# A change to a kernel

A Trainium2 kernel in Tile for eight cores. Each change is traced through the code before it is run; then its result is given, and at the end why.

## The inputs

From the reference program:

~~~python
kernel_name = 'mk_adj_preln_d1_adj_512_981dc4'
_drawn_inputs = setup_float32
def setup_float32(seed: int = 0):
    np.random.seed(seed)
    _w = jnp.asarray
    def _rec_inputs():
        import jax
        import jax.numpy as jnp
        _gk = jax.random.key(0)
        x = 7.22e-05 + 1 * jax.random.normal(jax.random.fold_in(_gk, 1), (16, 1024, 512), jnp.float32)
        _a = jax.random.bernoulli(jax.random.fold_in(_gk, 2), 0.00390625, (16, 1024, 1024))
        _a = jnp.logical_or(_a, jnp.swapaxes(_a, -1, -2))
        _a = jnp.logical_or(_a, jnp.eye(1024, dtype=bool))
        _af = _a.astype(jnp.float32)
        _af = _af * jax.random.uniform(jax.random.fold_in(_gk, 3), (16, 1024, 1024), jnp.float32, 0.05, 1)
        adj = _af
        return x, adj
    x, adj = _rec_inputs()
    def _L0_gnn_setup():
        import jax, jax.numpy as jnp
        import numpy as np
        B, N, D = (8, 2048, 512)
        key = jax.random.key(0)
        ks = jax.random.split(key, 8)
        scale = 0.5 / np.sqrt(D)
        x = jax.random.normal(ks[0], (B, N, D), dtype=jnp.float32)
        adj = jax.random.uniform(ks[1], (B, N, N), dtype=jnp.float32)
        Wq_w = jax.random.normal(ks[2], (D, D), dtype=jnp.float32) * scale
        Wk_w = jax.random.normal(ks[3], (D, D), dtype=jnp.float32) * scale
        Wv_w = jax.random.normal(ks[4], (D, D), dtype=jnp.float32) * scale
        Wq_b = jnp.zeros((D,), dtype=jnp.float32)
        Wk_b = jnp.zeros((D,), dtype=jnp.float32)
        Wv_b = jnp.zeros((D,), dtype=jnp.float32)
        return {'x': x, 'adj': adj, 'Wq_w': Wq_w, 'Wq_b': Wq_b, 'Wk_w': Wk_w, 'Wk_b': Wk_b, 'Wv_w': Wv_w, 'Wv_b': Wv_b}
    _L0_gnn_all = _L0_gnn_setup()
    _L0_gnn_in = {k: v for k, v in _L0_gnn_all.items() if k in ('Wq_w', 'Wq_b', 'Wk_w', 'Wk_b', 'Wv_w', 'Wv_b', )}
    del _L0_gnn_all
    return {
        "x": x,
        "adj": adj,
        "L0_gnn_Wq_w": _L0_gnn_in["Wq_w"],
        "L0_gnn_Wq_b": _L0_gnn_in["Wq_b"],
        "L0_gnn_Wk_w": _L0_gnn_in["Wk_w"],
        "L0_gnn_Wk_b": _L0_gnn_in["Wk_b"],
        "L0_gnn_Wv_w": _L0_gnn_in["Wv_w"],
        "L0_gnn_Wv_b": _L0_gnn_in["Wv_b"],
    }
def setup_float32(seed=0):
    import zlib
    import numpy as np
    out = dict(_drawn_inputs(seed))
    spreads = {'L0_gnn_Wq_b': (0.0, 0.1), 'L0_gnn_Wk_b': (0.0, 0.1), 'L0_gnn_Wv_b': (0.0, 0.1)}
    factors = {}
    for name, (base, spread) in spreads.items():
        noise = np.random.default_rng([zlib.crc32(name.encode()), seed]).standard_normal(out[name].shape)
        drawn = base * np.exp(spread * noise) if base else spread * noise
        out[name] = jnp.asarray(drawn.astype(out[name].dtype))
    for name, factor in factors.items():
        out[name] = (out[name] * factor).astype(out[name].dtype)
    return out
def setup_inputs():
    return {k: jnp.asarray(v).astype(jnp.bfloat16) for k, v in setup_float32(0).items()}
~~~

## The kernel

This version passes the check below.

~~~python
from concourse import mybir, bass
from concourse.libnrt import ArmIdentity
from concourse.kernels.custom_comms.operand import get_peer_info
from concourse.masks import make_identity
BF = mybir.dt.bfloat16
F32 = mybir.dt.float32
ALU = mybir.AluOpType
AF = mybir.ActivationFunctionType
ET = mybir.EngineType
N, D, EPS = 1024, 512, 1e-5
P = "L0_gnn_"
ALL = [list(range(8))]
def input_shard_spec():
    s = ("core_a", "core_b", "hbm")
    return {"x": (s, None, None), "adj": (s, None, None), P + "Wv_w": (s, None)}
def kernel(tc, ins, outs):
    nc = tc.nc
    x, adj, out = ins["x"], ins["adj"], outs[0]
    ov = out.rearrange("(r b) (t p) d -> r b t p d", r=8, p=128)
    pa = {}
    for k in range(128):
        a = ArmIdentity(k, n=128)
        pa[a.logical] = a.pa
    with (
        tc.tile_pool(name="const", bufs=1) as const,
        tc.tile_pool(name="recvp", bufs=1) as recvp,
        tc.tile_pool(name="work", bufs=2) as work,
        tc.tile_pool(name="small", bufs=4) as small,
        tc.tile_pool(name="psmm", bufs=4, space=bass.MemoryType.PSUM) as psmm,
        tc.tile_pool(name="psu", bufs=2, space=bass.MemoryType.PSUM) as psu,
        tc.tile_pool(name="psr", bufs=2, space=bass.MemoryType.PSUM) as psr,
    ):
        hrT = const.tile([128, 4, 4, 2, 4, 32], BF, name="hrT")
        warm = hrT[:].rearrange("p e c u a s -> p (e c u a s)")[:, 0:512]
        nc.vector.memset(warm, 0.0)
        ident = const.tile([128, 128], BF, name="ident")
        make_identity(nc, ident[:])
        epst = const.tile([128, 1], F32, name="epst")
        nc.vector.memset(epst[:], EPS)
        mhalf = const.tile([128, 8], F32, name="mhalf")
        nc.vector.memset(mhalf[:], -0.5)
        wq = const.tile([128, 4, D], BF, name="wq")
        wk = const.tile([128, 4, D], BF, name="wk")
        wv = const.tile([64, D], BF, name="wv")
        wvm = const.tile([128, 4, 64], BF, name="wvm")
        bq = const.tile([128, 4], BF, name="bq")
        bv = const.tile([128, D], BF, name="bv")
        x0p = [const.tile([128, 2, D], BF, name=f"x0p{g}") for g in range(4)]
        x1 = const.tile([128, 8, D], BF, name="x1")
        a4 = [[const.tile([128, 16, 256], BF, name=f"a4_{b}_{h}") for h in range(2)] for b in range(2)]
        recv = [recvp.tile([128, 7, D], BF, name=f"recv{k}") for k in range(8)]
        PAIRS = ((0, 1), (2, 3), (4, 5), (6, 7))
        def xt(b, t):
            if b == 1:
                return x1[:, t, :]
            g = next(g for g in range(4) if t in PAIRS[g])
            return x0p[g][:, PAIRS[g].index(t), :]
        xv = x.rearrange("b (t p) d -> b p t d", p=128)
        def load_x0(g):
            t = PAIRS[g][0]
            nc.sync.dma_start(x0p[g][:], xv[0, :, t:t + 2, :])
        def load_a(b, h):
            for q in range(4):
                src = adj[b, h * 512:(h + 1) * 512, q * 256:(q + 1) * 256].rearrange("(p r) c -> r p c", r=32)
                nc.sync.dma_start(a4[b][h][q * 32:(q + 1) * 32], src)
        wqv = ins[P + "Wq_w"].rearrange("(c p) d -> p c d", p=128)
        wkv = ins[P + "Wk_w"].rearrange("(c p) d -> p c d", p=128)
        load_x0(0)
        for c in range(4):
            if c == 1:
                load_x0(1)
            nc.sync.dma_start(wq[:, c, :], wqv[:, c, :])
            nc.sync.dma_start(wk[:, c, :], wkv[:, c, :])
            if c == 1:
                nc.sync.dma_start(bq[:], ins[P + "Wq_b"].rearrange("(c p) -> p c", p=128))
        nc.sync.dma_start(wv[:], ins[P + "Wv_w"][:, :])
        load_x0(2)
        load_x0(3)
        load_a(0, 0)
        nc.sync.dma_start(bv[:], ins[P + "Wv_b"][None, :].to_broadcast([128, D]))
        nc.sync.dma_start(x1[:], xv[1])
        load_a(0, 1)
        load_a(1, 0)
        load_a(1, 1)
        m = const.tile([128, 4, D], BF, name="m")
        wvt = const.tile([128, 8, 256], BF, name="wvt")
        cb = const.tile([128, 4], F32, name="cb")
        mv0 = [const.tile([128, 2, 2], F32, name=f"mv0_{g}") for g in range(4)]
        rs0 = [const.tile([128, 2], F32, name=f"rs0_{g}") for g in range(4)]
        mv1 = const.tile([128, 8, 2], F32, name="mv1")
        rs1 = const.tile([128, 8], F32, name="rs1")
        nb1 = const.tile([128, 8], F32, name="nb1")
        hT = [const.tile([128, 4, N], BF, name=f"hT{b}") for b in range(2)]
        bgd = []
        def fill(n):
            for _ in range(n):
                if bgd:
                    bgd.pop(0)()
        def dummies(n):
            ps = psu.tile([128, 512], F32, name="u")
            for _ in range(n):
                nc.tensor.matmul(ps[:], warm[:, 0:128], warm, start=True, stop=True)
        def bn0(st, g, k):
            nc.vector.bn_stats(st[:, k, :], x0p[g][:, k, :])
        def agg0(st, g):
            for k in range(2):
                nc.vector.bn_aggr(mv0[g][:, k, :], st[:, k, :])
        def sqrt0(g):
            nc.scalar.activation(rs0[g][:], mv0[g][:, :, 1], AF.Sqrt, bias=epst[:])
        def stats0(g):
            st = small.tile([128, 2, 6], F32, name="st")
            for k in range(2):
                bn0(st, g, k)
            agg0(st, g)
            sqrt0(g)
        def norm0(g):
            nc.vector.reciprocal(rs0[g][:], rs0[g][:])
            res = []
            for k in range(2):
                hn = small.tile([128, D], BF, name="hn")
                nc.vector.tensor_scalar(hn[:], x0p[g][:, k, :], mv0[g][:, k, 0:1], rs0[g][:, k:k + 1], ALU.subtract, ALU.mult)
                res.append(hn)
            return res
        def transpose_h(T, hn, dve=False, pool=None):
            hv = hT[0][:].rearrange("p c (t q s) -> p c t q s", t=8, q=4)
            ps = pool.tile([128, 4, 128], BF, name="mm" if pool is psmm else "rsum") if pool else psu.tile([128, 4, 128], BF, name="u")
            for c in range(4):
                nc.tensor.transpose(ps[:, c, :], hn[:, c * 128:(c + 1) * 128], ident[:])
            t0 = (T % 2) * 4
            dst = hv[:, :, t0:t0 + 4, T // 2, :]
            src = ps[:].rearrange("p c (t s) -> p c t s", t=4)
            if dve:
                nc.vector.tensor_scalar(dst, src, 0.0, None, ALU.max)
            else:
                nc.scalar.activation(dst, src, AF.Relu)
        def make_m(pss, ocs):
            for oc in ocs:
                for dc in range(4):
                    nc.tensor.matmul(pss[dc][:], wq[:, oc, dc * 128:(dc + 1) * 128], wk[:, oc, :], start=oc == 0, stop=oc == 3)
        def make_cb():
            ps = psr.tile([128, 4], F32, name="rsum")
            for ec in range(4):
                for oc in range(4):
                    nc.tensor.matmul(ps[:, ec:ec + 1], wk[:, oc, ec * 128:(ec + 1) * 128], bq[:, oc:oc + 1], start=oc == 0, stop=oc == 3)
            nc.scalar.copy(cb[:], ps[:])
        def make_wvt():
            ps = psu.tile([128, 4, 64], BF, name="u")
            for dc in range(4):
                nc.tensor.transpose(ps[:, dc, :], wv[:, dc * 128:(dc + 1) * 128], ident[0:64, 0:64])
            return ps
        def gather_wvt(ps):
            nc.vector.tensor_copy(wvm[:], ps[:])
            with tc.collective(replica_groups=ALL, shared_outs=[wvt[:]], sems=1, alternate_barrier_sems=True) as cc:
                cc.remote_dma_broadcast_einops(wvt[:], wvm[:].rearrange("p c o -> p (c o)"), remote_sem=cc.sems[0], repeat="R p f -> S p R f")
                cc.wait_inc(cc.sems[0], 16, acquire=[wvt[:]])
        def g_mm(b, ps, ec, i0, n):
            hv = hT[b][:].rearrange("p c (t q s) -> p c q t s", t=8, q=4)
            o = i0 % 512
            for dc in range(4):
                nc.tensor.matmul(ps[:, o:o + n], m[:, dc, ec * 128:(ec + 1) * 128], hv[:, dc, i0 // 256:(i0 + n) // 256],
                                 start=dc == 0, stop=dc == 3)
        def g_out(gT, ps, ec, ib):
            nc.scalar.activation(gT[:, ec, ib * 512:(ib + 1) * 512], ps[:], AF.Identity, bias=cb[:, ec:ec + 1])
        def make_g(b, gT, ib, nf=0, ecs=range(4)):
            for ec in ecs:
                ps = psmm.tile([128, 512], F32, name="mm")
                g_mm(b, ps, ec, ib * 512, 512)
                g_out(gT, ps, ec, ib)
                fill(nf)
        def make_v(b, v, ts, nf=0):
            for t in ts:
                ps = psmm.tile([128, D], F32, name="mm")
                for dc in range(4):
                    nc.tensor.matmul(ps[:], hT[b][:, dc, t * 128:(t + 1) * 128], wvt[:].rearrange("p r (c o) -> p c r o", c=4)[:, dc], start=dc == 0, stop=dc == 3)
                nc.scalar.copy(v[:, t, :].rearrange("p (h c) -> p h c", h=2)[:, :, 0:256], ps[:].rearrange("p (h c) -> p h c", h=2))
                fill(nf)
        def transpose_a(b, q):
            at = work.tile([128, 8, 256], BF, name="at", bufs=3)
            def one(t):
                src = a4[b][q // 2][:, (q % 2) * 8:(q % 2) * 8 + 8, t * 32:(t + 2) * 32].rearrange("p a (t s) -> p t a s", t=2)
                nc.vector.transpose(at[:, t:t + 2, :].rearrange("p t (a r) -> p t a r", r=32), src)
            for t in range(0, 8, 2):
                bgd.append(lambda t=t: one(t))
            return at
        def scores(b, gT, at, i0, n, nf=1, k=None):
            w = work.tile([128, 8, n], BF, name="w", bufs=3)
            k = k or 512 // n
            o = i0 % 256
            for t0 in range(0, 8, k):
                ps = psmm.tile([128, k, n], F32, name="mm")
                for t in range(k):
                    for dc in range(4):
                        nc.tensor.matmul(ps[:, t, :], hT[b][:, dc, (t0 + t) * 128:(t0 + t + 1) * 128], gT[:, dc, i0:i0 + n],
                                         start=dc == 0, stop=dc == 3)
                e = small.tile([128, k, n], BF, name="e", bufs=3)
                nc.scalar.activation(e[:], ps[:], AF.Exp)
                nc.vector.tensor_tensor(w[:, t0:t0 + k, :], e[:], at[:, t0:t0 + k, o:o + n], ALU.mult)
                fill(nf)
            return w
        ris = {}
        def attend_a(b, w, v, T, k=0, early=False):
            u = psu.tile([128, 257], F32, name="u")
            ri = small.tile([128, 1], F32, name="ri")
            ris[T] = ri
            if early:
                r = psmm.tile([128, 1], F32, name="mm")
            for t in range(8):
                if early and t == 6:
                    for z in range(8):
                        nc.tensor.matmul(r[:], w[:, z, :], v[:, z, 256:257], start=z == 0, stop=z == 7)
                    nc.vector.reciprocal(ri[:], r[:])
                n = 256 if early else 257
                nc.tensor.matmul(u[:, 0:n], w[:, t, k * 128:(k + 1) * 128], v[:, t, 0:n], start=t == 0, stop=t == 7)
            if not early:
                nc.vector.reciprocal(ri[:], u[:, 256:257])
            xo = xt(b, T)[:, 0:256]
            nc.vector.scalar_tensor_tensor(xo, u[:, 0:256], ri[:], xo, ALU.mult, ALU.add)
        def attend_b(b, w, v, T, k=0):
            u = psr.tile([128, 256], F32, name="rsum")
            for t in range(8):
                nc.tensor.matmul(u[:], w[:, t, k * 128:(k + 1) * 128], v[:, t, 258:514], start=t == 0, stop=t == 7)
            xo = xt(b, T)[:, 256:512]
            nc.vector.scalar_tensor_tensor(xo, u[:], ris[T][:], xo, ALU.mult, ALU.add)
        def attend(b, w, v, i0, nf=2):
            for k in range(2):
                attend_a(b, w, v, i0 // 128 + k, k)
                attend_b(b, w, v, i0 // 128 + k, k)
                fill(nf)
        def ln1():
            def st1(t):
                st = small.tile([128, 2, 6], F32, name="st")
                for k in range(2):
                    nc.vector.bn_stats(st[:, k, :], x1[:, t + k, :])
                for k in range(2):
                    nc.vector.bn_aggr(mv1[:, t + k, :], st[:, k, :])
            def rs():
                nc.gpsimd.tensor_scalar_add(rs1[:], mv1[:, :, 1], EPS)
                nc.gpsimd.tensor_tensor(rs1[:], rs1[:], mhalf[:], ALU.pow)
                nc.gpsimd.tensor_tensor(nb1[:], mv1[:, :, 0], rs1[:], ALU.mult)
                nc.gpsimd.tensor_scalar_mul(nb1[:], nb1[:], -1.0)
            for t in range(0, 8, 2):
                bgd.append(lambda t=t: st1(t))
            bgd.append(rs)
        def ln1b():
            held = {}
            def nr(t):
                hr = small.tile([128, D], BF, name="hn")
                nc.scalar.activation(hr[:], x1[:, t, :], AF.Relu, bias=nb1[:, t:t + 1], scale=rs1[:, t:t + 1])
                held[t] = hr
            def tr(t):
                nc.vector.transpose(hrT[:, :, :, t % 2, t // 2, :].rearrange("p e c s -> p c e s"),
                                    held.pop(t)[:].rearrange("p (c e s) -> p c e s", c=4, s=32))
            def step(t):
                if t < 8:
                    nr(t)
                    nc.gpsimd.tensor_tensor(x1[:, t, :], x1[:, t, :], bv[:], ALU.add)
                if t > 0:
                    tr(t - 1)
            for t in range(9):
                bgd.append(lambda t=t: step(t))
            bgd.append(shuffle)
        def shuffle():
            dst = hT[1][:].rearrange("p c (u q z) -> p (c u) q z", u=2, q=4)
            src = hrT[:].rearrange("p e c u a s -> p e (c u) (a s)")
            for q in range(4):
                for e in range(4):
                    nc.sync.dma_start(dst[e * 32:(e + 1) * 32, :, q, :], src[q * 32:(q + 1) * 32, e])
        def exchange(b, pieces):
            with tc.collective(replica_groups=ALL, sems=len(pieces), alternate_barrier_sems=True, shared_outs=[r[:] for r in recv]) as cc:
                for arm in tc.SwitchCoreId([ET.Pool, ET.SP], n=128):
                    rank = arm.logical % 8
                    base = arm.logical - rank
                    if rank == 0:
                        cc.wait_entry_barrier(synchronizes=[recv[0][:]])
                        tot = sum(bin(get_peer_info(pa[base + r], pa[base]).peer_dma_mask).count("1") for r in range(1, 8))
                        lag = {len(pieces) - 2: 2, len(pieces) - 1: 0} if len(pieces) > 8 else {}
                        own = list(pieces)
                        for s, (k, lo, hi) in enumerate(pieces):
                            for _ in range(lag.get(s, 1)):
                                ko, l, h = own.pop(0)
                                nc.sync.dma_start(ov[0, b, ko][:, l:h], xt(b, ko)[:, l:h])
                            cc.wait_inc(cc.sems[s], tot, acquire=[recv[k][:, :, lo:hi]])
                            nc.sync.dma_start(ov[1:8, b, k].rearrange("r p d -> p r d")[:, :, lo:hi], recv[k][:, :, lo:hi])
                    else:
                        to = get_peer_info(arm.pa, pa[base])
                        for s, (k, lo, hi) in enumerate(pieces):
                            cc.remote_dma(recv[k][:, rank - 1, lo:hi], xt(b, k)[:, lo:hi], remote_sem=cc.sems[s], pid=to.peer_pid,
                                          routing_id=to.peer_routing_id, dma_engine_mask=to.peer_dma_mask)
        def new_gv():
            v = work.tile([128, 8, 516], BF, name="v")
            nc.vector.memset(v[:, :, 256:258], 1.0)
            return work.tile([128, 4, N], BF, name="gT", bufs=1), v
        def add_bv0(g):
            for k in range(2):
                nc.gpsimd.tensor_tensor(x0p[g][:, k, :], x0p[g][:, k, :], bv[:], ALU.add)
        with tc.manual_schedule(engines={ET.PE, ET.DVE, ET.Activation, ET.Pool}):
            dums = small.tile([128, 1], F32, name="dums", bufs=1)
            nc.scalar.activation(dums[:], epst[:], AF.Sqrt)
            dummies(7)
            pss = []
            for dc in range(4):
                psm = psmm.tile([128, D], F32, name="mm")
                pss.append(psm)
            make_m(pss, (0, 1, 2))
            stats0(0)
            stats0(1)
            h = norm0(0) + norm0(1)
            transpose_h(0, h[0])
            transpose_h(1, h[1])
            transpose_h(2, h[2], True, psr)
            transpose_h(3, h[3], True, psr)
            make_m(pss, (3,))
            psw = make_wvt()
            st2 = small.tile([128, 2, 6], F32, name="st")
            bn0(st2, 2, 0)
            gather_wvt(psw)
            bn0(st2, 2, 1)
            agg0(st2, 2)
            for dc in range(4):
                nc.scalar.copy(m[:, dc, :], pss[dc][:])
            sqrt0(2)
            st3 = small.tile([128, 2, 6], F32, name="st")
            bn0(st3, 3, 0)
            h = norm0(2)
            bn0(st3, 3, 1)
            agg0(st3, 3)
            g0, v0 = new_gv()
            pg = []
            for ec in range(2):
                psg = psu.tile([128, 512], F32, name="u")
                pg.append(psg)
            hv = hT[0][:].rearrange("p c (t q s) -> p c q t s", t=8, q=4)
            for dc in range(4):
                for ec in range(2):
                    nc.tensor.matmul(pg[ec][:], m[:, dc, ec * 128:(ec + 1) * 128], hv[:, dc, 0:2], start=dc == 0, stop=dc == 3)
            make_cb()
            g_out(g0, pg[0], 0, 0)
            sqrt0(3)
            h += norm0(3)
            transpose_h(4, h[0], False, psmm)
            transpose_h(5, h[1], False, psmm)
            g_out(g0, pg[1], 1, 0)
            make_g(0, g0, 0, 0, (2, 3))
            transpose_h(6, h[2], True, psr)
            transpose_h(7, h[3], True, psr)
            dume = small.tile([128, 1], F32, name="dume", bufs=1)
            nc.scalar.activation(dume[:], epst[:], AF.Exp)
            ln1()
            at0 = transpose_a(0, 0)
            at1 = transpose_a(0, 1)
            pg = []
            for ec in range(2):
                psg = psu.tile([128, 512], F32, name="u")
                pg.append(psg)
                g_mm(0, psg, ec, 512, 256)
            for ec in range(2):
                g_mm(0, pg[ec], ec, 768, 256)
                g_out(g0, pg[ec], ec, 1)
                fill(3)
            make_g(0, g0, 1, 2, (2, 3))
            for g in range(4):
                add_bv0(g)
            make_v(0, v0, range(3), 1)
            ln1b()
            make_v(0, v0, range(3, 8), 1)
            w0 = scores(0, g0, at0, 0, 256, 1)
            w1 = scores(0, g0, at1, 256, 256, 1)
            at2 = transpose_a(0, 2)
            attend(0, w0, v0, 0, 2)
            fill(99)
            at3 = transpose_a(0, 3)
            w2 = scores(0, g0, at2, 512, 256, 0)
            attend(0, w1, v0, 256, 2)
            fill(99)
            w3 = scores(0, g0, at3, 768, 256)
            at0 = transpose_a(1, 0)
            attend(0, w2, v0, 512)
            fill(99)
            g1, v1 = new_gv()
            make_g(1, g1, 0)
            attend(0, w3, v0, 768)
            at1 = transpose_a(1, 1)
            make_g(1, g1, 1, 1)
            exchange(0, [(k, 0, D) for k in range(8)])
            fill(99)
            w = scores(1, g1, at0, 0, 128, 0)
            at2 = transpose_a(1, 2)
            make_v(1, v1, range(8), 1)
            attend_a(1, w, v1, 0)
            for T in range(1, 7):
                wn = scores(1, g1, (at0, at1, at2, at3 if T > 5 else None)[T // 2], T * 128, 128, 0)
                attend_b(1, w, v1, T - 1)
                w = wn
                attend_a(1, w, v1, T)
                if T == 2:
                    at3 = transpose_a(1, 3)
                fill(1)
            attend_b(1, w, v1, 6)
            w = scores(1, g1, at3, 896, 128, 0, k=2)
            attend_a(1, w, v1, 7, early=True)
            attend_b(1, w, v1, 7)
            exchange(1, [(k, 0, D) for k in range(4)] + [(k, lo, lo + 256) for k in (4, 5, 6, 7) for lo in (0, 256)])
~~~

## The check

Each version is built for the chip and then run in the instruction-level simulator with its race detector on. The run must end, and the outputs must be finite and agree with the reference within bounds. A version can fail by a data race, a semaphore race, a deadlock, NaN or inf, wrong values, a read of memory that it has not written, or a refusal by the build. The simulator fills memory that was never written with NaN and refuses most reads of bytes that still belong to an earlier tile. Tile gives a tile its slot at its first write; tiles of one tag take their slots in the order in which the code first writes them, while other ready work may be reordered; a deadlock over slots is found when the kernel is built.

## Change 1, to the kernel above

~~~diff
--- before.py
+++ after.py
@@ -12,7 +12,7 @@
 ALL = [list(range(8))]
 def input_shard_spec():
     s = ("core_a", "core_b", "hbm")
-    return {"x": (s, None, None), "adj": (s, None, None), P + "Wv_w": (s, None)}
+    return {"x": (s, None, None), "adj": (s, None, None), P + "Wk_w": (None, s)}
 def kernel(tc, ins, outs):
     nc = tc.nc
     x, adj, out = ins["x"], ins["adj"], outs[0]
@@ -40,51 +40,56 @@
         mhalf = const.tile([128, 8], F32, name="mhalf")
         nc.vector.memset(mhalf[:], -0.5)
         wq = const.tile([128, 4, D], BF, name="wq")
-        wk = const.tile([128, 4, D], BF, name="wk")
-        wv = const.tile([64, D], BF, name="wv")
-        wvm = const.tile([128, 4, 64], BF, name="wvm")
+        wk = const.tile([128, 4, 64], BF, name="wk")
+        wkd = const.tile([128, 4, 2, 64], BF, name="wkd")
+        wv = const.tile([128, 4, D], BF, name="wv")
+        msl = const.tile([128, 258], BF, name="msl")
         bq = const.tile([128, 4], BF, name="bq")
         bv = const.tile([128, D], BF, name="bv")
         x0p = [const.tile([128, 2, D], BF, name=f"x0p{g}") for g in range(4)]
         x1 = const.tile([128, 8, D], BF, name="x1")
         a4 = [[const.tile([128, 16, 256], BF, name=f"a4_{b}_{h}") for h in range(2)] for b in range(2)]
         recv = [recvp.tile([128, 7, D], BF, name=f"recv{k}") for k in range(8)]
-        PAIRS = ((0, 1), (2, 3), (4, 5), (6, 7))
+        PAIRS = ((0, 2), (4, 6), (1, 3), (5, 7))
         def xt(b, t):
             if b == 1:
                 return x1[:, t, :]
             g = next(g for g in range(4) if t in PAIRS[g])
             return x0p[g][:, PAIRS[g].index(t), :]
         xv = x.rearrange("b (t p) d -> b p t d", p=128)
+        x0v = x.rearrange("b (u w p) d -> b w p u d", w=2, p=128)
         def load_x0(g):
-            t = PAIRS[g][0]
-            nc.sync.dma_start(x0p[g][:], xv[0, :, t:t + 2, :])
-        def load_a(b, h):
+            u = 2 * (g % 2)
+            nc.sync.dma_start(x0p[g][:], x0v[0, g // 2, :, u:u + 2, :])
+        def load_a(b, h, n=1):
             for q in range(4):
                 src = adj[b, h * 512:(h + 1) * 512, q * 256:(q + 1) * 256].rearrange("(p r) c -> r p c", r=32)
-                nc.sync.dma_start(a4[b][h][q * 32:(q + 1) * 32], src)
-        wqv = ins[P + "Wq_w"].rearrange("(c p) d -> p c d", p=128)
-        wkv = ins[P + "Wk_w"].rearrange("(c p) d -> p c d", p=128)
+                for z in range(0, 16, 16 // n):
+                    nc.sync.dma_start(a4[b][h][q * 32:(q + 1) * 32, z:z + 16 // n], src[:, z:z + 16 // n])
+        wqv = ins[P + "Wq_w"].rearrange("(p c) d -> p c d", p=128)
+        wkv = ins[P + "Wk_w"].rearrange("(p c) d -> p c d", p=128)
+        wvv = ins[P + "Wv_w"].rearrange("(c p) d -> p c d", p=128)
         load_x0(0)
+        load_x0(1)
         for c in range(4):
-            if c == 1:
-                load_x0(1)
-            nc.sync.dma_start(wq[:, c, :], wqv[:, c, :])
-            nc.sync.dma_start(wk[:, c, :], wkv[:, c, :])
-            if c == 1:
-                nc.sync.dma_start(bq[:], ins[P + "Wq_b"].rearrange("(c p) -> p c", p=128))
-        nc.sync.dma_start(wv[:], ins[P + "Wv_w"][:, :])
+            nc.sync.dma_start(wv[:, c, :], wvv[:, c, :])
         load_x0(2)
+        nc.sync.dma_start(wk[:], wkv)
+        nc.sync.dma_start(bq[:], ins[P + "Wq_b"].rearrange("(p c) -> p c", p=128))
+        nc.sync.dma_start(wq[:], wqv)
         load_x0(3)
-        load_a(0, 0)
+        for t in range(0, 8):
+            nc.sync.dma_start(x1[:, t, :], xv[1, :, t, :])
+        load_a(0, 0, 2)
         nc.sync.dma_start(bv[:], ins[P + "Wv_b"][None, :].to_broadcast([128, D]))
-        nc.sync.dma_start(x1[:], xv[1])
         load_a(0, 1)
         load_a(1, 0)
         load_a(1, 1)
-        m = const.tile([128, 4, D], BF, name="m")
-        wvt = const.tile([128, 8, 256], BF, name="wvt")
+        mg = const.tile([128, 8, 258], BF, name="mg")
+        wvt = const.tile([128, 4, D], BF, name="wvt")
         cb = const.tile([128, 4], F32, name="cb")
+        nm = const.tile([128, 1], F32, name="nm")
+        ssq = const.tile([128, 1], F32, name="ssq")
         mv0 = [const.tile([128, 2, 2], F32, name=f"mv0_{g}") for g in range(4)]
         rs0 = [const.tile([128, 2], F32, name=f"rs0_{g}") for g in range(4)]
         mv1 = const.tile([128, 8, 2], F32, name="mv1")
@@ -107,12 +112,12 @@
                 nc.vector.bn_aggr(mv0[g][:, k, :], st[:, k, :])
         def sqrt0(g):
             nc.scalar.activation(rs0[g][:], mv0[g][:, :, 1], AF.Sqrt, bias=epst[:])
-        def stats0(g):
-            st = small.tile([128, 2, 6], F32, name="st")
-            for k in range(2):
-                bn0(st, g, k)
-            agg0(st, g)
-            sqrt0(g)
+        def stats_act(g, k):
+            junk = small.tile([128, D], BF, name="junk", bufs=1)
+            nc.scalar.activation(junk[:], x0p[g][:, k, :], AF.Copy, scale=-1.0 / D, accum_out=nm[:])
+            yield
+            nc.scalar.activation(junk[:], x0p[g][:, k, :], AF.Square, bias=nm[:], accum_out=ssq[:])
+            yield
         def norm0(g):
             nc.vector.reciprocal(rs0[g][:], rs0[g][:])
             res = []
@@ -133,31 +138,34 @@
                 nc.vector.tensor_scalar(dst, src, 0.0, None, ALU.max)
             else:
                 nc.scalar.activation(dst, src, AF.Relu)
-        def make_m(pss, ocs):
-            for oc in ocs:
-                for dc in range(4):
-                    nc.tensor.matmul(pss[dc][:], wq[:, oc, dc * 128:(dc + 1) * 128], wk[:, oc, :], start=oc == 0, stop=oc == 3)
-        def make_cb():
-            ps = psr.tile([128, 4], F32, name="rsum")
-            for ec in range(4):
+        def make_wvt(c):
+            ps = psmm.tile([128, 4, 128], BF, name="mm")
+            for dc in range(4):
+                nc.tensor.transpose(ps[:, dc, :], wv[:, c, dc * 128:(dc + 1) * 128], ident[:])
+            return ps
+        def make_m():
+            ps = psu.tile([128, 4, 64], F32, name="u")
+            for dc in range(4):
                 for oc in range(4):
-                    nc.tensor.matmul(ps[:, ec:ec + 1], wk[:, oc, ec * 128:(ec + 1) * 128], bq[:, oc:oc + 1], start=oc == 0, stop=oc == 3)
-            nc.scalar.copy(cb[:], ps[:])
-        def make_wvt():
-            ps = psu.tile([128, 4, 64], BF, name="u")
-            for dc in range(4):
-                nc.tensor.transpose(ps[:, dc, :], wv[:, dc * 128:(dc + 1) * 128], ident[0:64, 0:64])
-            return ps
-        def gather_wvt(ps):
-            nc.vector.tensor_copy(wvm[:], ps[:])
-            with tc.collective(replica_groups=ALL, shared_outs=[wvt[:]], sems=1, alternate_barrier_sems=True) as cc:
-                cc.remote_dma_broadcast_einops(wvt[:], wvm[:].rearrange("p c o -> p (c o)"), remote_sem=cc.sems[0], repeat="R p f -> S p R f")
-                cc.wait_inc(cc.sems[0], 16, acquire=[wvt[:]])
+                    nc.tensor.matmul(ps[:, dc, :], wq[:, oc, dc * 128:(dc + 1) * 128], wk[:, oc, :], start=oc == 0, stop=oc == 3)
+            pc = psr.tile([128, 1], F32, name="rsum")
+            for oc in range(4):
+                nc.tensor.matmul(pc[:], wkd[:, oc].rearrange("p a e -> p (a e)"), bq[:, oc:oc + 1], start=oc == 0, stop=oc == 3)
+            nc.vector.tensor_copy(msl[:, 256:258].bitcast(F32), pc[:])
+            nc.vector.tensor_copy(msl[:, 0:256], ps[:].rearrange("p c e -> p (c e)"))
+        def gather_m():
+            with tc.collective(replica_groups=ALL, shared_outs=[mg[:]], sems=1, alternate_barrier_sems=True) as cc:
+                cc.remote_dma_broadcast_einops(mg[:], msl[:], remote_sem=cc.sems[0], repeat="R p f -> S p R f")
+                cc.wait_inc(cc.sems[0], 16, acquire=[mg[:]])
+        def get_cb():
+            cv = mg[:].rearrange("p (c a) f -> p a c f", a=2)
+            for a in range(2):
+                nc.scalar.copy(cb[a * 64:(a + 1) * 64, :, None], cv[a * 64:(a + 1) * 64, a, :, 256:258].bitcast(F32))
         def g_mm(b, ps, ec, i0, n):
             hv = hT[b][:].rearrange("p c (t q s) -> p c q t s", t=8, q=4)
             o = i0 % 512
             for dc in range(4):
-                nc.tensor.matmul(ps[:, o:o + n], m[:, dc, ec * 128:(ec + 1) * 128], hv[:, dc, i0 // 256:(i0 + n) // 256],
+                nc.tensor.matmul(ps[:, o:o + n], mg[:, 2 * ec:2 * ec + 2, dc * 64:(dc + 1) * 64], hv[:, dc, i0 // 256:(i0 + n) // 256],
                                  start=dc == 0, stop=dc == 3)
         def g_out(gT, ps, ec, ib):
             nc.scalar.activation(gT[:, ec, ib * 512:(ib + 1) * 512], ps[:], AF.Identity, bias=cb[:, ec:ec + 1])
@@ -171,7 +179,7 @@
             for t in ts:
                 ps = psmm.tile([128, D], F32, name="mm")
                 for dc in range(4):
-                    nc.tensor.matmul(ps[:], hT[b][:, dc, t * 128:(t + 1) * 128], wvt[:].rearrange("p r (c o) -> p c r o", c=4)[:, dc], start=dc == 0, stop=dc == 3)
+                    nc.tensor.matmul(ps[:], hT[b][:, dc, t * 128:(t + 1) * 128], wvt[:, dc, :], start=dc == 0, stop=dc == 3)
                 nc.scalar.copy(v[:, t, :].rearrange("p (h c) -> p h c", h=2)[:, :, 0:256], ps[:].rearrange("p (h c) -> p h c", h=2))
                 fill(nf)
         def transpose_a(b, q):
@@ -296,73 +304,73 @@
         with tc.manual_schedule(engines={ET.PE, ET.DVE, ET.Activation, ET.Pool}):
             dums = small.tile([128, 1], F32, name="dums", bufs=1)
             nc.scalar.activation(dums[:], epst[:], AF.Sqrt)
+            nc.gpsimd.tensor_copy(wkd[:], wk[:, :, None, :].to_broadcast([128, 4, 2, 64]))
             dummies(7)
-            pss = []
-            for dc in range(4):
-                psm = psmm.tile([128, D], F32, name="mm")
-                pss.append(psm)
-            make_m(pss, (0, 1, 2))
-            stats0(0)
-            stats0(1)
-            h = norm0(0) + norm0(1)
+            st0 = small.tile([128, 2, 6], F32, name="st")
+            bn0(st0, 0, 0)
+            bn0(st0, 0, 1)
+            agg0(st0, 0)
+            sa = stats_act(1, 1)
+            next(sa)
+            st1 = small.tile([128, 2, 6], F32, name="st")
+            bn0(st1, 1, 0)
+            nc.vector.bn_aggr(mv0[1][:, 0, :], st1[:, 0, :])
+            sqrt0(0)
+            next(sa)
+            nc.scalar.activation(rs0[1][:, 0:1], mv0[1][:, 0, 1:2], AF.Sqrt, bias=epst[:])
+            nc.scalar.activation(rs0[1][:, 1:2], ssq[:], AF.Sqrt, bias=epst[:], scale=1.0 / D)
+            h = norm0(0)
+            nc.vector.reciprocal(rs0[1][:], rs0[1][:])
+            for k in range(2):
+                hn = small.tile([128, D], BF, name="hn")
+                h.append(hn)
+            nc.vector.tensor_scalar(h[2][:], x0p[1][:, 0, :], mv0[1][:, 0, 0:1], rs0[1][:, 0:1], ALU.subtract, ALU.mult)
+            nc.vector.tensor_scalar(h[3][:], x0p[1][:, 1, :], nm[:], rs0[1][:, 1:2], ALU.add, ALU.mult)
+            for c in range(4):
+                psw = make_wvt(c)
+                if c == 3:
+                    nc.vector.tensor_copy(wvt[:, :, c * 128:(c + 1) * 128], psw[:])
+                else:
+                    nc.scalar.copy(wvt[:, :, c * 128:(c + 1) * 128], psw[:])
             transpose_h(0, h[0])
-            transpose_h(1, h[1])
-            transpose_h(2, h[2], True, psr)
-            transpose_h(3, h[3], True, psr)
-            make_m(pss, (3,))
-            psw = make_wvt()
+            transpose_h(2, h[1])
+            transpose_h(4, h[2], True, psr)
+            transpose_h(6, h[3], True, psr)
             st2 = small.tile([128, 2, 6], F32, name="st")
             bn0(st2, 2, 0)
-            gather_wvt(psw)
             bn0(st2, 2, 1)
             agg0(st2, 2)
-            for dc in range(4):
-                nc.scalar.copy(m[:, dc, :], pss[dc][:])
+            g0, v0 = new_gv()
+            make_v(0, v0, range(1))
             sqrt0(2)
+            make_m()
+            gather_m()
+            h = norm0(2)
             st3 = small.tile([128, 2, 6], F32, name="st")
             bn0(st3, 3, 0)
-            h = norm0(2)
             bn0(st3, 3, 1)
             agg0(st3, 3)
-            g0, v0 = new_gv()
-            pg = []
-            for ec in range(2):
-                psg = psu.tile([128, 512], F32, name="u")
-                pg.append(psg)
-            hv = hT[0][:].rearrange("p c (t q s) -> p c q t s", t=8, q=4)
-            for dc in range(4):
-                for ec in range(2):
-                    nc.tensor.matmul(pg[ec][:], m[:, dc, ec * 128:(ec + 1) * 128], hv[:, dc, 0:2], start=dc == 0, stop=dc == 3)
-            make_cb()
-            g_out(g0, pg[0], 0, 0)
+            make_v(0, v0, range(1, 2))
             sqrt0(3)
             h += norm0(3)
-            transpose_h(4, h[0], False, psmm)
-            transpose_h(5, h[1], False, psmm)
-            g_out(g0, pg[1], 1, 0)
-            make_g(0, g0, 0, 0, (2, 3))
-            transpose_h(6, h[2], True, psr)
+            make_v(0, v0, range(2, 3))
+            transpose_h(1, h[0], True)
+            transpose_h(3, h[1], True)
+            make_v(0, v0, range(3, 4))
+            transpose_h(5, h[2], True, psr)
             transpose_h(7, h[3], True, psr)
             dume = small.tile([128, 1], F32, name="dume", bufs=1)
             nc.scalar.activation(dume[:], epst[:], AF.Exp)
             ln1()
             at0 = transpose_a(0, 0)
+            make_v(0, v0, range(4, 8), 1)
             at1 = transpose_a(0, 1)
-            pg = []
-            for ec in range(2):
-                psg = psu.tile([128, 512], F32, name="u")
-                pg.append(psg)
-                g_mm(0, psg, ec, 512, 256)
-            for ec in range(2):
-                g_mm(0, pg[ec], ec, 768, 256)
-                g_out(g0, pg[ec], ec, 1)
-                fill(3)
-            make_g(0, g0, 1, 2, (2, 3))
+            get_cb()
+            make_g(0, g0, 0, 2)
             for g in range(4):
                 add_bv0(g)
-            make_v(0, v0, range(3), 1)
             ln1b()
-            make_v(0, v0, range(3, 8), 1)
+            make_g(0, g0, 1, 2)
             w0 = scores(0, g0, at0, 0, 256, 1)
             w1 = scores(0, g0, at1, 256, 256, 1)
             at2 = transpose_a(0, 2)
~~~

### Trace

**1. Hunks in order.**
- Shard spec: `Wv_w` arrives whole, [512,512]. `Wk_w` is split on axis 1, [512,64] per core.
- Tiles: `wk` shrinks. `wkd`, `msl`, `mg`, `nm`, `ssq` and `junk` are new. `wv` and `wvt` change shape. `wvm` and `m` go.
- `PAIRS`, `load_x0`, `load_a` and the load order change; wq/wk/bq rows become `(p c)`.
- `stats_act` replaces `stats0`. `make_wvt`, `make_m`, `gather_m`, `get_cb`, `g_mm` and `make_v` are rewritten.
- The schedule is reordered: V comes before G, and the collective now carries M.

**2. Group loads.** Does `x0p[g]` hold the tiles that `xt` names? `x0v` gives t = 2u+w. For g=0, w=0 and u=0,1 give t 0,2. g=1 gives 4,6, g=2 gives 1,3, and g=3 gives 5,7. `PAIRS = ((0, 2), (4, 6), (1, 3), (5, 7))` agrees, and the transposes use T=0,2,4,6 and then 1,3,5,7 with matching `h` entries.

**3. Early V.** `make_v(0, v0, range(1))` runs before the odd T. `t0 = (T % 2) * 4` sends even T to column blocks t=0..3, with q=T//2 running 0..3. After T=0,2,4,6, columns 0..511 are complete. V tiles 0..3 need only those, and `range(4, 8)` follows T=7. First reads follow the writes.

**4. Wv.** `ps[:, dc, :]` is the transpose of o-block c, d-block dc, and lands at `wvt[:, :, c*128:(c+1)*128]`. Thus `wvt[:, dc, :]` is [128 d, 512 o], the right operand of `make_v`. Four `psmm` tiles use four slots; ACT frees three and DVE one, none of them waiting on a later PE instruction.

**5. M.** wq, wk and bq all use o=4p+c, so each `oc` contracts the same rows. `ps` [128,4,64] F32 is 1 KiB, inside one bank. The dc groups run to completion one after another. The Trainium skill's PSUM page says a first matmul clears bits over the bank but leaves data, so a finished dc=0 survives dc=1's start. `msl` columns dc*64+e go to `mg[:, r]`. `g_mm` takes ranks 2ec and 2ec+1 at dc*64, which is e = ec*128..+127 as [128,2,64]: 128 stationary columns.

**6. cb.** `wkd` repeats the 64 columns, so `pc` partition a*64+e holds cb for local e. `msl[:, 256:258].bitcast(F32)` starts at byte 512, and the rank step is 516 bytes; both divide by 4. `get_cb` for a=1, c=3 reads partitions 64..127 of rank 7 into `cb[64:128, 3]`, e=448..511. The start partition is 64 for both operands. `wkd` is written by Pool from `wk`, after its load and before the matmul that reads it.

**7. Could the fp32 halves seen as bf16 be NaN?** The low half of a cb value can have an all-ones exponent. Only the broadcast moves those two columns as BF. Matmuls read 0:256 and `scalar.copy` reads them as F32, so no arithmetic sees the pattern. Whether a copy is tested for finiteness is not printed; that remains a small doubt.

**8. Statistics on ACT.** Copy with scale -1/D and `accum_out=nm` yields -mean. Square with bias `nm` sums (x-mean)² in F32. Sqrt with scale 1/D and eps gives the deviation. `h[3]` uses `ALU.add` with `nm`, the right sign. `h[2]` uses `mv0[1][:, 0]`, aggregated from `st1[:, 0]`, the only half written; `st1[:, 1]` is never read. `rs0[1]` has both columns written before its reciprocal. The low-precision `junk` output is unread and the accumulators are F32.

**9. Collective.** `shared_outs=[mg[:]]`, source [128,258], destination [128,8,258], wait 16, and `acquire=[mg[:]]` covers every reader. `mg` has no local writer. The removed `wvt` gather takes its wait away, but `wvt` is now local and Tile orders its copies. Pool's copy of `wkd` precedes it and depends only on a load.

**10. Slots.** psu order is dummies, T0, T2, `make_m`, T1, T3; psr order is T4, T6, `pc`, T5, T7. Each is released by an ACT or DVE read already issued by then. For `hn`, the second four wait for T0,2,4,6 on PE, which wait on nothing later. ACT's `sqrt0(3)` waits for DVE `agg0(3)`, after `norm0(2)`, which waits for the earlier `sqrt0(2)`. No cycle.

**11. Background queue.** `make_v` 4..7 pops four `st1`. `at1` is queued next. `make_g(0, g0, 0, 2)` pops `rs`, four of `at0` and three of `at1`. `ln1b` then adds ten. The second `make_g` pops the last `at1` and steps 0..6. `w0` pops steps 7 and 8 and the shuffle. Thus at0 and at1 are whole before `scores`, and `rs` precedes every `nr`.

**12. Space.** Const: large tiles 93476 plus small ones 292 = 93768. recv 57344. work 12288+12288+16512+8192 = 49280. small 4096+3072+1024+192+16+8 = 8408. Total 208800; 32-byte padding adds about 550, giving 209.4 thousand against about 212992. It fits with roughly 3.6 KB left.

**13. Adjacency loads.** `load_a(0, 0, 2)` uses z=0 and 8, each 8 of 16; the halves cover `a4[0][0]`. The eight x1 loads cover every t.

**14. Weighing.** No printed line breaks an order, index or space rule. The riskiest new access is the fp32 bias packed in the bf16 broadcast. It is closed for layout by the 516-byte step and `acquire=[mg[:]]`; bitcast of the strided view, the two-dimensional stationary operand and a finiteness test on copies rest on unprinted builder and simulator behaviour. The forecast is a pass.

Verdict before the run: it passes the check (chance of passing: 75 in 100).

### Result

The version was refused by the build.

~~~text
AssertionError: matmul: the stationary operand (lhsT) lowers to [[2064, 128], [258, 2], [1, 64]], which must be a [K, M] pattern with exactly one free dimension (got 3 dims including the partition dim); slice or rearrange lhsT so its free dims merge (the compiler back end: "RHS AP can only have one free dimension")
~~~

## Trying a fix

The build wants a stationary operand with one free dimension and got [[2064, 128], [258, 2], [1, 64]]. A partition of `mg` holds 8 * 258 = 2064 elements. In `g_mm`, `mg[:, 2 * ec:2 * ec + 2, dc * 64:(dc + 1) * 64]` takes two ranks 258 apart and 64 columns of each. After column 63 the next operand column is 258 - 63 = 195 elements on, so the two dimensions cannot merge. The change set this off when `g_mm` began to read `mg` instead of `m`. Each dc needs its 512 columns side by side. A second whole M tile would take 4096 bytes where step 12 leaves about 3.6 KB, so `wv`, which nothing reads after `make_wvt`, can hold it. The other stationary operands, `wkd` included, merge.

~~~diff
--- before.py
+++ after.py
@@ -159,4 +159,11 @@
                 cc.wait_inc(cc.sems[0], 16, acquire=[mg[:]])
         def get_cb():
+            for dc in range(4):
+                dst = wv[:, dc, :].rearrange("p (r e) -> p r e", r=8)
+                src = mg[:, :, dc * 64:(dc + 1) * 64]
+                if dc % 2:
+                    nc.vector.tensor_copy(dst, src)
+                else:
+                    nc.scalar.copy(dst, src)
             cv = mg[:].rearrange("p (c a) f -> p a c f", a=2)
             for a in range(2):
@@ -166,5 +173,5 @@
             o = i0 % 512
             for dc in range(4):
-                nc.tensor.matmul(ps[:, o:o + n], mg[:, 2 * ec:2 * ec + 2, dc * 64:(dc + 1) * 64], hv[:, dc, i0 // 256:(i0 + n) // 256],
+                nc.tensor.matmul(ps[:, o:o + n], wv[:, dc, ec * 128:(ec + 1) * 128], hv[:, dc, i0 // 256:(i0 + n) // 256],
                                  start=dc == 0, stop=dc == 3)
         def g_out(gT, ps, ec, ib):
~~~

The copies put rank r's column e at r * 64 + e, so `g_mm` reads 128 adjacent columns in the order of the old `m`. They wait for the gather through `acquire=[mg[:]]` and for the transposes that read `wv`; every G matmul follows them. No space is added and no slot order changes. What the first fault may have hidden is the F32 bitcast of strided `mg` or the bias halves sent as BF; both look right in layout, so a pass is likelier. Chance of passing: 77 in 100.

The patched version produced NaN or inf.

~~~text
concourse.bass_interp.WorkerFailure: Worker process crashed during simulation: 4 (exit code 1), 7 (exit code 1)
Worker 4 raised bass_rust.NonfiniteError: msl_130 has 2 nan elements, 0.006056201550387597%
(The other workers' errors are in this exception's `raised`, and on stderr.)
~~~

### A second try, on top of the first

The first try's fault is gone: the build accepts the stationary operand and the simulation starts. Another fault that it hid now shows, the doubt of step 7. `msl` has 128 * 258 = 33024 BF elements, and 2 of them are 0.00606 percent, as worker 4 prints. `msl[:, 256:258].bitcast(F32)` stores a cb value as two halves. Its low half is mantissa bits, and where eight of them fall in the BF exponent field as ones it reads as NaN or inf. The broadcast reads `msl[:]` as BF, so these are likely the two. Worker 7's text is left out. One repair is to send bias columns that are BF numbers. A BF value and its BF remainder fit the same two columns; a single rounded value would lose precision.

~~~diff
--- before.py
+++ after.py
@@ -152,5 +152,6 @@
             for oc in range(4):
                 nc.tensor.matmul(pc[:], wkd[:, oc].rearrange("p a e -> p (a e)"), bq[:, oc:oc + 1], start=oc == 0, stop=oc == 3)
-            nc.vector.tensor_copy(msl[:, 256:258].bitcast(F32), pc[:])
+            nc.vector.tensor_copy(msl[:, 256:257], pc[:])
+            nc.vector.tensor_tensor(msl[:, 257:258], pc[:], msl[:, 256:257], ALU.subtract)
             nc.vector.tensor_copy(msl[:, 0:256], ps[:].rearrange("p c e -> p (c e)"))
         def gather_m():
@@ -168,5 +169,5 @@
             cv = mg[:].rearrange("p (c a) f -> p a c f", a=2)
             for a in range(2):
-                nc.scalar.copy(cb[a * 64:(a + 1) * 64, :, None], cv[a * 64:(a + 1) * 64, a, :, 256:258].bitcast(F32))
+                nc.vector.tensor_tensor(cb[a * 64:(a + 1) * 64, :, None], cv[a * 64:(a + 1) * 64, a, :, 256:257], cv[a * 64:(a + 1) * 64, a, :, 257:258], ALU.add)
         def g_mm(b, ps, ec, i0, n):
             hv = hT[b][:].rearrange("p c (t q s) -> p c q t s", t=8, q=4)
~~~

Every element of `msl` is now a finite BF number, and the sum in F32 restores cb to roughly 16 bits. The subtract takes one input from PSUM, and the add's two SBUF inputs start on the same partition. Both run on DVE, before any G bias is read, with no new tile or slot. What remains is a fault later in the run, such as a race or wrong values, that the early stop hid. Chance of passing: 85 in 100.

The patched version passed the check.

The run confirms both mends together; the second patch had no run without the first, and the patched version was not run on a chip. For the check this cures both faults: `g_mm` reads adjacent columns, and the bias travels as finite BF numbers. The message does not give the columns of the two NaN, but the last patch changes only how the bias columns of `msl` are written and read, and the run passes, so they lay there. `wkd` repeats the 64 columns, so one such bias value shows as two elements. The broadcast copies between tiles of one dtype, so the two halves would have arrived as the same F32 value: the last patch removes the patterns that the simulator refuses, not a wrong result. The first try said that each dc needs its 512 columns side by side; it is enough that each matmul's own 128 lie so, and the try laid out all 512. Given up are F32 precision of `cb` and matmuls straight from `mg`, which now wait for four copies through `wv`.

## Why change 1 failed

Two rules decide the case, and both come from the runs. Outside the DoubleRow perf modes, the build takes a stationary operand only if its free dims merge into one. Before the change `m[:, dc, ec * 128:(ec + 1) * 128]` was contiguous, and the gathered `wvt` was the moving operand of `make_v`, where several free dims built.

The second rule is that the simulator can test an operand for finite values in the dtype in which it is read, even where the data is only moved, as the broadcast moves `msl`. The run of the first try shows that such a test exists; the pass without the bitcast bears out that the dtype of the read matters. An F32 value that is finite can hold a half that is NaN as BF. Before the change this could not arise: `cb` was computed on each core in F32 and never sent, and the gather carried only `wvm`, BF values.

On a chip. The build refuses this version, so no program exists and nothing reaches a chip.

The trace in hindsight. Step 5 stopped short at "`g_mm` takes ranks 2ec and 2ec+1 at dc*64, which is e = ec*128..+127 as [128,2,64]: 128 stationary columns." It counted columns and checked values, but never wrote out the steps or asked whether an lhsT may have two free dims. The code hinted at the rule: every lhsT of the first kernel has one free dim, and the changed code flattens `wkd[:, oc].rearrange("p a e -> p (a e)")`, where steps 64 and 1 do merge. Multi-dim patterns such as `hv[...]` stood only in the moving place.

Step 7 found the right pattern, an all-ones exponent in the low half, but left the test as "a small doubt" because "no arithmetic sees the pattern". The run shows that a test applies without arithmetic. With 64 different bias values on each of eight cores, each held twice, an exponent of eight ones was to be expected somewhere, so the doubt was not small. Step 14 named both doubts and still forecast a pass.

Step 10 is inexact on one tile: the tile of `dummies` is never read, so its slot comes free after its own matmuls; the finding of no cycle stands.

To carry over. When a gather changes the layout of a matmul's stationary operand, write out its [step, count] pairs and check that the free dims merge into one; a total of 128 columns is not enough. And when a value is packed into a tile of a narrower dtype, ask whether each part is a finite number in every dtype in which it is read, even if it is only moved.
